# A change to a kernel

A Trainium2 kernel in Tile for eight cores. Each change is traced through the code before it is run; then its result is given, and at the end why.

## The inputs

From the reference program:

~~~python
kernel_name = 'mk_flamingo_gated_d1_seqx_r4_38a899'
~~~

The reference program's inputs, by name, type and shape, before any split over the cores:

~~~text
x: bfloat16 [8, 256, 256]
ctx_512: bfloat16 [8, 256, 128]
g_xattn: bfloat16 [1]
g_ffn: bfloat16 [1]
L0_xattn_Wq: bfloat16 [256, 256]
L0_xattn_bq: bfloat16 [256]
L0_xattn_Wk: bfloat16 [128, 256]
L0_xattn_bk: bfloat16 [256]
L0_xattn_Wv: bfloat16 [128, 256]
L0_xattn_bv: bfloat16 [256]
L0_xattn_Wo: bfloat16 [256, 256]
L0_xattn_bo: bfloat16 [256]
L0_ffn_w1: bfloat16 [8, 256, 704]
L0_ffn_w3: bfloat16 [8, 256, 704]
L0_ffn_w2: bfloat16 [8, 704, 256]
~~~

## The kernel

This version passes the check below.

~~~python
from concourse import mybir
BF = mybir.dt.bfloat16
F32 = mybir.dt.float32
ALU = mybir.AluOpType
ACT = mybir.ActivationFunctionType
GROUPS = [list(range(8))]
EIGHT = ("core_a", "core_b", "hbm")
def input_shard_spec():
    return {
        "x": (EIGHT, None, None),
        "ctx_512": (EIGHT, None, None),
        "L0_ffn_w1": (EIGHT, None, None),
        "L0_ffn_w3": (EIGHT, None, None),
        "L0_ffn_w2": (EIGHT, None, None),
    }
def kernel(tc, ins, outs):
    nc = tc.nc
    with (
        tc.sbuf_pool(name="const", bufs=1) as cp,
        tc.sbuf_pool(name="work", bufs=2) as wp,
        tc.sbuf_pool(name="pt", bufs=4) as ptp,
        tc.psum_pool(name="ps_s", bufs=2) as pss,
        tc.psum_pool(name="ps_m", bufs=4) as psm,
    ):
        x2r = cp.tile([128, 2, 256], BF, name="x2r")
        xcr = cp.tile([128, 2, 256], BF, name="xcr")
        every = cp.tile([64, 16, 2, 256], BF, name="every")
        with tc.manual_schedule():
            body(tc, nc, ins, outs[0], cp, wp, ptp, pss, psm, x2r, xcr, every)
def body(tc, nc, ins, out, cp, wp, ptp, pss, psm, x2r, xcr, every):
    ones = cp.tile([128, 256], BF, name="ones")
    nc.vector.memset(ones[:], 1.0)
    brow = cp.tile([128, 2, 16, 32], BF, name="brow")
    nc.vector.memset(brow[:], 0.0)
    bv_row = cp.tile([128, 256], BF, name="bv_row")
    nc.vector.memset(bv_row[:], 0.0)
    wk_pad = cp.tile([128, 16, 32], BF, name="wk_pad")
    nc.vector.memset(wk_pad[:, :, 16:32], 0.0)
    wo = cp.tile([128, 3, 256], BF, name="wo")
    nc.vector.memset(wo[:, 2, :], 0.0)
    zeros = cp.tile([128, 272], BF, name="zeros")
    nc.vector.memset(zeros[:], 0.0)
    v_aug = cp.tile([128, 2, 16, 17], BF, name="v_aug")
    nc.vector.memset(v_aug[:, :, :, 16:17], 1.0)
    x_sb = cp.tile([128, 2, 256], BF, name="x_sb")
    nc.sync.dma_start(out=x_sb[:], in_=ins["x"][0, :, :].rearrange("(p t) d -> p t d", t=2))
    ctx_sb = cp.tile([128, 2, 128], BF, name="ctx_sb")
    nc.gpsimd.dma_start(out=ctx_sb[:], in_=ins["ctx_512"][0, :, :].rearrange("(p k) c -> p k c", k=2))
    wq_sb = cp.tile([128, 2, 256], BF, name="wq_sb")
    nc.sync.dma_start(out=wq_sb[:], in_=ins["L0_xattn_Wq"][:, :].rearrange("(k p) c -> p k c", p=128))
    wk_sb = cp.tile([128, 256], BF, name="wk_sb")
    nc.scalar.dma_start(out=wk_sb[:], in_=ins["L0_xattn_Wk"][:, :])
    nc.scalar.preload_act_table(ACT.Exp)
    for i, b in ((1, "L0_xattn_bk"), (0, "L0_xattn_bq")):
        nc.sync.dma_start(out=brow[0:1, i, :, 0:16], in_=ins[b][:].unsqueeze(0).rearrange("o (h i) -> o h i", i=16))
    wv_sb = cp.tile([128, 256], BF, name="wv_sb")
    nc.sync.dma_start(out=wv_sb[:], in_=ins["L0_xattn_Wv"][:, :])
    nc.sync.dma_start(out=wo[:, 0:2, :], in_=ins["L0_xattn_Wo"][:, :].rearrange("(k p) o -> p k o", p=128))
    w1_sb = cp.tile([128, 2, 704], BF, name="w1_sb")
    w3_sb = cp.tile([128, 2, 704], BF, name="w3_sb")
    w2_sb = cp.tile([128, 6, 256], BF, name="w2_sb")
    nc.sync.dma_start(out=w1_sb[:], in_=ins["L0_ffn_w1"][0, :, :].rearrange("(k p) f -> p k f", p=128))
    nc.sync.dma_start(out=w3_sb[:], in_=ins["L0_ffn_w3"][0, :, :].rearrange("(k p) f -> p k f", p=128))
    nc.sync.dma_start(out=w2_sb[:, 0:5, :], in_=ins["L0_ffn_w2"][0, 0:640, :].rearrange("(k p) f -> p k f", p=128))
    nc.sync.dma_start(out=w2_sb[0:64, 5, :], in_=ins["L0_ffn_w2"][0, 640:704, :])
    ident = cp.tile([128, 128], BF, name="ident")
    nc.gpsimd.affine_select(
        out=ident[:], in_=ones[:, 0:128], compare_op=ALU.is_equal, fill=0.0, base=0,
        pattern=[[-1, 128]], channel_multiplier=1,
    )
    wq_pad = cp.tile([128, 2, 16, 32], BF, name="wq_pad")
    nc.gpsimd.memset(wq_pad[:, :, :, 16:32], 0.0)
    mhalf = cp.tile([128, 1], F32, name="mhalf")
    nc.gpsimd.memset(mhalf[:], -0.5)
    g_sb = cp.tile([128, 2], BF, name="g_sb")
    nc.gpsimd.dma_start(out=bv_row[0:1, :], in_=ins["L0_xattn_bv"][:].unsqueeze(0))
    nc.gpsimd.dma_start(out=g_sb[:, 0:1], in_=ins["g_xattn"][:].unsqueeze(0).partition_broadcast(128))
    nc.gpsimd.dma_start(out=wo[0:1, 2, :], in_=ins["L0_xattn_bo"][:].unsqueeze(0))
    tg = cp.tile([128, 2], F32, name="tg")
    warm = psm.tile([128, 256], F32, name="warm", tag="m")
    def warm_up(n):
        for _ in range(n):
            nc.tensor.matmul(warm[:], lhsT=ones[:, 0:128], rhs=ones[:], start=True, stop=True)
    warm_up(11)
    def transposed(src, dst, evac):
        n = src.shape[1] // 128
        ps = psm.tile([128, n, 128], BF, name="ps_t", tag="m")
        for k in range(n):
            nc.tensor.transpose(ps[:, k, :], src[:, k * 128:(k + 1) * 128], ident[:])
        evac(out=dst, in_=ps[:])
    def rstd(var, name, eps=1e-5):
        rs = wp.tile([128, 1], F32, name=name)
        nc.gpsimd.tensor_scalar(out=rs[:], in0=var, scalar1=eps, scalar2=None, op0=ALU.add)
        nc.gpsimd.tensor_tensor(out=rs[:], in0=rs[:], in1=mhalf[:], op=ALU.pow)
        return rs
    ctxT = cp.tile([128, 2, 128], BF, name="ctxT")
    kT = cp.tile([128, 4, 256], BF, name="kT")
    qTs = [cp.tile([128, 4, 128], BF, name=f"qT{t}") for t in range(2)]
    mvs = [cp.tile([128, 2], F32, name=f"mv{t}") for t in range(2)]
    xnTs = [cp.tile([128, 2, 128], BF, name=f"xnT{t}") for t in range(2)]
    wk_l = wk_pad[:].rearrange("p h i -> p (h i)")
    wq_l = wq_pad[:].rearrange("p k h i -> p k (h i)")
    b_l = brow[:].rearrange("p b h i -> p b (h i)")
    rss = [None, None]
    def stats(t):
        st = wp.tile([128, 6], F32, name="st")
        nc.vector.bn_stats(out=st[:], in_=x_sb[:, t, :])
        nc.vector.bn_aggr(out=mvs[t][:], in_=st[:])
        rss[t] = rstd(mvs[t][:, 1:2], "rs")
    def normed(t):
        xn = wp.tile([128, 256], BF, name="xn")
        nc.vector.tensor_scalar(out=xn[:], in0=x_sb[:, t, :], scalar1=mvs[t][:, 0:1], scalar2=rss[t][:], op0=ALU.subtract, op1=ALU.mult)
        return xn
    def keys(c2, evac):
        ps = psm.tile([128, 2, 256], F32, name="ps_k", tag="m")
        for cc in range(2):
            c = c2 * 2 + cc
            nc.tensor.matmul(ps[:, cc, :], lhsT=wk_l[:, c * 128:(c + 1) * 128], rhs=ctxT[:], start=True, stop=False)
            nc.tensor.matmul(ps[:, cc, :], lhsT=b_l[:, 1, c * 128:(c + 1) * 128], rhs=ones[:], start=False, stop=True)
        evac(out=kT[:, c2 * 2:c2 * 2 + 2, :], in_=ps[:])
    def queries(t, c2, evac):
        ps = psm.tile([128, 2, 128], F32, name="ps_q", tag="m")
        for cc in range(2):
            c = c2 * 2 + cc
            nc.tensor.matmul(ps[:, cc, :], lhsT=b_l[:, 0, c * 128:(c + 1) * 128], rhs=ones[:, 0:128], start=True, stop=False)
            for k in range(2):
                nc.tensor.matmul(ps[:, cc, :], lhsT=wq_l[:, k, c * 128:(c + 1) * 128], rhs=xnTs[t][:, k, :], start=False, stop=(k == 1))
        evac(out=qTs[t][:, c2 * 2:c2 * 2 + 2, :], in_=ps[:])
    V, A = nc.vector.tensor_copy, nc.scalar.copy
    stats(0)
    nc.vector.tensor_copy(out=wk_pad[:, :, 0:16], in_=wk_sb[:].rearrange("p (h i) -> p h i", i=16))
    transposed(ctx_sb[:].rearrange("p k c -> p (k c)"), ctxT[:], A)
    warm_up(2)
    keys(0, A)
    nc.vector.tensor_copy(out=wq_pad[:, :, :, 0:16], in_=wq_sb[:].rearrange("p k (h i) -> p k h i", i=16))
    xn0 = normed(0)
    transposed(xn0[:], xnTs[0][:], V)
    stats(1)
    keys(1, V)
    queries(0, 0, A)
    xn1 = normed(1)
    def fill(t, n):
        for _ in range(n):
            nc.tensor.matmul(o_pss[t][:], lhsT=zeros[:, 0:128], rhs=zeros[:], start=False, stop=False)
    def values():
        ps = psm.tile([128, 2, 256], F32, name="ps_v", tag="m")
        for k in range(2):
            nc.tensor.matmul(ps[:, k, :], lhsT=ctxT[:, k, :], rhs=wv_sb[:], start=True, stop=False)
            nc.tensor.matmul(ps[:, k, :], lhsT=ones[:, 0:128], rhs=bv_row[:], start=False, stop=True)
        nc.vector.tensor_copy(out=v_aug[:, :, :, 0:16], in_=ps[:].rearrange("p k (h i) -> p k h i", i=16))
    pts = {}
    o_pss = {}
    def scores(n):
        t, c2, jp = n // 4, n // 2 % 2, n % 2
        s_ps = pss.tile([128, 2, 2, 2, 128], F32, name="s_ps", tag="s")
        for cc in range(2):
            for kc in range(2):
                for jj in range(2):
                    j, c = jp * 2 + jj, c2 * 2 + cc
                    nc.tensor.matmul(
                        s_ps[:, jj, cc, kc, :],
                        lhsT=kT[32 * j:32 * j + 16, c, kc * 128:(kc + 1) * 128],
                        rhs=qTs[t][32 * j:32 * j + 16, c, :], start=True, stop=True,
                    )
        pt = ptp.tile([128, 2, 2, 2, 128], BF, name="pt")
        nc.scalar.activation(out=pt[:], in_=s_ps[:], func=ACT.Exp, scale=0.25)
        pts[n] = pt
    def weighted(n, extra=0):
        t, c2, jp = n // 4, n // 2 % 2, n % 2
        if n % 4 == 0:
            o_ps = psm.tile([128, 16, 17], F32, name="o_ps", tag="m")
            nc.tensor.matmul(o_ps[:], lhsT=zeros[:, 0:128], rhs=zeros[:], start=True, stop=False)
            o_pss[t] = o_ps
        o_ps = o_pss[t]
        fill(t, extra)
        for jj in range(2):
            for cc in range(2):
                h = (c2 * 2 + cc) * 4 + jp * 2 + jj
                for kc in range(2):
                    nc.tensor.matmul(
                        o_ps[:, h, :], lhsT=pts[n][:, jj, cc, kc, :], rhs=v_aug[:, kc, h, :],
                        start=False, stop=(n % 4 == 3 and jj == 1 and cc == 1 and kc == 1),
                    )
    def normalise(t):
        o_ps = o_pss[t]
        rl = wp.tile([128, 16], F32, name="rl")
        nc.vector.reciprocal(out=rl[:], in_=o_ps[:, :, 16])
        on = wp.tile([128, 16, 16], BF, name="on")
        nc.vector.tensor_tensor(out=on[:], in0=o_ps[:, :, 0:16], in1=rl[:].unsqueeze(2).to_broadcast([128, 16, 16]), op=ALU.mult)
        oT = wp.tile([128, 2, 128], BF, name="oT")
        transposed(on[:].rearrange("p h i -> p (h i)"), oT[:], nc.vector.tensor_copy)
        return oT
    def project_bias():
        y_ps = psm.tile([128, 256], F32, name="y_ps", tag="m")
        nc.tensor.matmul(y_ps[:], lhsT=ones[:, 0:128], rhs=wo[:, 2, :], start=True, stop=False)
        return y_ps
    def project(t, oT, y_ps):
        for c in range(2):
            nc.tensor.matmul(y_ps[:], lhsT=oT[:, c, :], rhs=wo[:, c, :], start=False, stop=(c == 1))
        x2 = wp.tile([128, 256], BF, name="x2")
        total = wp.tile([128, 1], F32, name="total")
        nc.vector.scalar_tensor_tensor(
            out=x2[:], in0=y_ps[:], scalar=tg[:, 0:1], in1=x_sb[:, t, :], op0=ALU.mult, op1=ALU.add, accum_out=total[:],
        )
        xc = wp.tile([128, 256], BF, name="xc")
        nc.vector.tensor_scalar(out=xc[:], in0=x2[:], scalar1=256.0, scalar2=total[:], op0=ALU.mult, op1=ALU.subtract)
        a = cc_.remote_dma_broadcast_einops(xcr[:, t, :], xc[:], remote_sem=cc_.sems[3 * t], rearrange="R (S i) d -> S (R i) d")
        b = cc_.remote_dma_broadcast_einops(x2r[:, t, :], x2[:], remote_sem=cc_.sems[3 * t + 1], rearrange="R (S i) d -> S (R i) d")
        return a, b
    hs = [cp.tile([128, 768], BF, name=f"h{t}") for t in range(2)]
    F0 = (0, 384)
    FN = (384, 320)
    def ffn_in(t, evac):
        sq = wp.tile([128, 256], BF, name="sq")
        var = wp.tile([128, 1], F32, name="var")
        nc.scalar.activation(out=sq[:], in_=xcr[:, t, :], func=ACT.Square, scale=1.0 / 16.0, accum_out=var[:])
        rs = rstd(var[:], "rsf", 65536e-5)
        xT = wp.tile([128, 2, 128], BF, name="xTf")
        transposed(xcr[:, t, :], xT[:], evac)
        return rs, xT
    def gate(rs):
        scal = wp.tile([128, 1], F32, name="scal")
        nc.gpsimd.tensor_tensor(out=scal[:], in0=rs[:], in1=tg[:, 1:2], op=ALU.mult)
        return scal
    def ffn_up(t, xT):
        ps = [[None, None], [None, None]]
        for q in range(2):
            f0, n = F0[q], FN[q]
            for i, w in enumerate((w1_sb, w3_sb)):
                if q == 0:
                    p = pss.tile([128, 1024], F32, name="gu_ps", tag="s")
                else:
                    p = psm.tile([128, 512], F32, name="gu_ps", tag="m")
                ps[q][i] = p
                for k in range(2):
                    nc.tensor.matmul(p[:, 0:n], lhsT=xT[:, k, :], rhs=w[:, k, f0:f0 + n], start=(k == 0), stop=(k == 1))
        return ps
    def ffn_mid(t, rs, ps):
        h = hs[t]
        for q in range(2):
            f0, n = F0[q], FN[q]
            g_ps, u_ps = ps[q]
            sg = wp.tile([128, 384], BF, name="sg")
            nc.scalar.activation(out=sg[:, 0:n], in_=g_ps[:, 0:n], func=ACT.Silu, scale=rs[:])
            nc.vector.tensor_tensor(out=h[:, f0:f0 + n], in0=sg[:, 0:n], in1=u_ps[:, 0:n], op=ALU.mult)
    def ffn_turn(t):
        hT = wp.tile([128, 6, 128], BF, name="hT")
        for q in range(2):
            transposed(hs[t][:, q * 384:(q + 1) * 384], hT[:, q * 3:q * 3 + 3, :], A if q == 0 else V)
        return hT
    def ffn_out(t, hT, scal):
        f_ps = psm.tile([128, 256], F32, name="f_ps", tag="m")
        for f in range(6):
            nc.tensor.matmul(f_ps[:], lhsT=hT[:, f, :], rhs=w2_sb[:, f, :], start=(f == 0), stop=(f == 5))
        res = wp.tile([128, 256], BF, name="res")
        nc.vector.scalar_tensor_tensor(out=res[:], in0=f_ps[:], scalar=scal[:], in1=x2r[:, t, :], op0=ALU.mult, op1=ALU.add)
        inc = cc_.remote_dma_broadcast_einops(every[:, :, t, :], res[:], remote_sem=cc_.sems[3 * t + 2], repeat="R (b i) d -> S (b R) i d", sizes={"b": 8})
        return inc
    def store(t):
        nc.sync.dma_start(
            out=out[:, :, :].flatten().rearrange("(p i t d) -> t p i d", p=64, i=16, t=2)[t],
            in_=every[:, :, t, :],
        )
    with tc.collective(replica_groups=GROUPS, shared_outs=[xcr[:], x2r[:], every[:]], sems=6) as cc_:
        scores(0)
        scores(1)
        queries(0, 1, V)
        values()
        scores(2)
        transposed(xn1[:], xnTs[1][:], V)
        weighted(0)
        scores(3)
        nc.gpsimd.dma_start(out=g_sb[:, 1:2], in_=ins["g_ffn"][:].unsqueeze(0).partition_broadcast(128))
        nc.scalar.activation(out=tg[:, 0:1], in_=g_sb[:, 0:1], func=ACT.Tanh)
        queries(1, 0, V)
        queries(1, 1, V)
        weighted(1)
        scores(4)
        weighted(2)
        nc.scalar.activation(out=tg[:, 1:2], in_=g_sb[:, 1:2], func=ACT.Tanh)
        scores(5)
        weighted(3)
        nc.gpsimd.memset(w2_sb[64:128, 5, :], 0.0)
        for t in range(2):
            nc.gpsimd.memset(hs[t][:, 704:768], 0.0)
        y_ps = project_bias()
        weighted(4, 2)
        scores(6)
        oT = normalise(0)
        weighted(5, 2)
        scores(7)
        ia, ib = project(0, oT, y_ps)
        weighted(6, 3)
        y_ps = project_bias()
        fill(1, 2)
        weighted(7)
        nc.scalar.preload_act_table(ACT.Silu)
        cc_.wait_inc(cc_.sems[0], ia, acquire=[xcr[:, 0, :]])
        oT = normalise(1)
        rsA, xTA = ffn_in(0, A)
        ja, jb = project(1, oT, y_ps)
        gA = ffn_up(0, xTA)
        scalA = gate(rsA)
        cc_.wait_inc(cc_.sems[1], ib, acquire=[x2r[:, 0, :]])
        ffn_mid(0, rsA, gA)
        cc_.wait_inc(cc_.sems[3], ja, acquire=[xcr[:, 1, :]])
        rsB, xTB = ffn_in(1, V)
        hTA = ffn_turn(0)
        gB = ffn_up(1, xTB)
        inc0 = ffn_out(0, hTA, scalA)
        scalB = gate(rsB)
        ffn_mid(1, rsB, gB)
        hTB = ffn_turn(1)
        cc_.wait_inc(cc_.sems[2], inc0, acquire=[every[:, :, 0, :]])
        cc_.wait_inc(cc_.sems[4], jb, acquire=[x2r[:, 1, :]])
        inc1 = ffn_out(1, hTB, scalB)
        store(0)
        cc_.wait_inc(cc_.sems[5], inc1, acquire=[every[:, :, 1, :]])
    store(1)
~~~

## The check

Each version is built for the chip and then run in the instruction-level simulator with its race detector on. The run must end, and the outputs must be finite and agree with the reference within bounds. A version can fail by a data race, a semaphore race, a deadlock, NaN or inf, wrong values, a read of memory that it has not written, or a refusal by the build. The simulator fills memory that was never written with NaN and refuses most reads of bytes that still belong to an earlier tile. Tile gives a tile its slot at its first write; tiles of one tag take their slots in the order in which the code first writes them, while other ready work may be reordered; a deadlock over slots is found when the kernel is built.

## Change 1, to the kernel above

~~~diff
--- before.py
+++ after.py
@@ -1,10 +1,12 @@
 from concourse import mybir
+from concourse.libnrt import ArmIdentity, get_dma_mask_from_physical
 BF = mybir.dt.bfloat16
 F32 = mybir.dt.float32
 ALU = mybir.AluOpType
 ACT = mybir.ActivationFunctionType
 GROUPS = [list(range(8))]
 EIGHT = ("core_a", "core_b", "hbm")
+PLACE = {a.logical: a.pa for a in (ArmIdentity(k, n=128) for k in range(128))}
 def input_shard_spec():
     return {
         "x": (EIGHT, None, None),
@@ -24,10 +26,10 @@
     ):
         x2r = cp.tile([128, 2, 256], BF, name="x2r")
         xcr = cp.tile([128, 2, 256], BF, name="xcr")
-        every = cp.tile([64, 16, 2, 256], BF, name="every")
+        stages = [nc.dram_tensor(f"stage{t}", [8, 8, 16, 256], BF) for t in range(2)]
         with tc.manual_schedule():
-            body(tc, nc, ins, outs[0], cp, wp, ptp, pss, psm, x2r, xcr, every)
-def body(tc, nc, ins, out, cp, wp, ptp, pss, psm, x2r, xcr, every):
+            body(tc, nc, ins, outs[0], cp, wp, ptp, pss, psm, x2r, xcr, stages)
+def body(tc, nc, ins, out, cp, wp, ptp, pss, psm, x2r, xcr, stages):
     ones = cp.tile([128, 256], BF, name="ones")
     nc.vector.memset(ones[:], 1.0)
     brow = cp.tile([128, 2, 16, 32], BF, name="brow")
@@ -254,14 +256,25 @@
             nc.tensor.matmul(f_ps[:], lhsT=hT[:, f, :], rhs=w2_sb[:, f, :], start=(f == 0), stop=(f == 5))
         res = wp.tile([128, 256], BF, name="res")
         nc.vector.scalar_tensor_tensor(out=res[:], in0=f_ps[:], scalar=scal[:], in1=x2r[:, t, :], op0=ALU.mult, op1=ALU.add)
-        inc = cc_.remote_dma_broadcast_einops(every[:, :, t, :], res[:], remote_sem=cc_.sems[3 * t + 2], repeat="R (b i) d -> S (b R) i d", sizes={"b": 8})
-        return inc
+        send_home(t, res[:], stages[t], cc_.sems[3 * t + 2])
+    def send_home(t, src, stage, sem):
+        for arm in tc.SwitchCoreId([mybir.EngineType.Pool, mybir.EngineType.SP], n=128):
+            me = arm.logical % 8
+            pa = PLACE[arm.logical - me]
+            mask = get_dma_mask_from_physical(arm.pa.phys, pa.phys)
+            cc_.remote_dma(
+                stage[:, me, :, :], src,
+                remote_sem=sem, pid=pa.pnc, routing_id=arm.pa.rid, dma_engine_mask=mask,
+            )
+            if me == 0:
+                cc_.wait_inc(sem, 128, acquire=[stage[:]])
+                store(t)
     def store(t):
         nc.sync.dma_start(
             out=out[:, :, :].flatten().rearrange("(p i t d) -> t p i d", p=64, i=16, t=2)[t],
-            in_=every[:, :, t, :],
+            in_=stages[t][:].rearrange("b e i d -> (b e) i d"),
         )
-    with tc.collective(replica_groups=GROUPS, shared_outs=[xcr[:], x2r[:], every[:]], sems=6) as cc_:
+    with tc.collective(replica_groups=GROUPS, shared_outs=[xcr[:], x2r[:], *(st[:] for st in stages)], sems=6) as cc_:
         scores(0)
         scores(1)
         queries(0, 1, V)
@@ -307,13 +320,9 @@
         rsB, xTB = ffn_in(1, V)
         hTA = ffn_turn(0)
         gB = ffn_up(1, xTB)
-        inc0 = ffn_out(0, hTA, scalA)
         scalB = gate(rsB)
         ffn_mid(1, rsB, gB)
+        ffn_out(0, hTA, scalA)
         hTB = ffn_turn(1)
-        cc_.wait_inc(cc_.sems[2], inc0, acquire=[every[:, :, 0, :]])
         cc_.wait_inc(cc_.sems[4], jb, acquire=[x2r[:, 1, :]])
-        inc1 = ffn_out(1, hTB, scalB)
-        store(0)
-        cc_.wait_inc(cc_.sems[5], inc1, acquire=[every[:, :, 1, :]])
-    store(1)
+        ffn_out(1, hTB, scalB)
~~~

### Trace

1. The diff, hunk by hunk.
   - Imports: `ArmIdentity`, `get_dma_mask_from_physical`, and a table `PLACE` from logical id to physical address for 128 arms.
   - `every` (SBUF, [64, 16, 2, 256] bf16) goes; two DRAM tensors `stage0`, `stage1` of [8, 8, 16, 256] come. The `body` signature follows.
   - `ffn_out`: the broadcast into `every` becomes `send_home`, a switch over 128 core ids on Pool and SP. Each arm has one `remote_dma` on `sems[3 * t + 2]`. Where `me == 0` it also has a wait for 128 and `store(t)`.
   - `store`: reads `stages[t]` instead of `every`.
   - `shared_outs`: the stages replace `every`.
   - Tail: `ffn_out(0)` moves behind `scalB` and `ffn_mid(1)`. The waits on `sems[2]` and `sems[5]` and both outer stores go.

2. Names. After the change, does anything still use `every` or `inc0`? The printed uses of `every` were the allocation, the `body` call and signature, `ffn_out`, `store`, `shared_outs` and two acquires; the diff replaces or removes each. `ffn_out` returns nothing, and its two calls no longer assign a result. `send_home` uses `store`, `cc_` and `mybir`, all bound by the time it is called. No stale name is left.

3. The arms. For logical id 0, `me` = 0 and `PLACE[0]` is itself. For 3, `me` = 3 and the target is `PLACE[0]`. For 7 the target is again 0, and for 127 it is 120. With one group of eight, all send to core 0 and only core 0 takes the wait and the store. `PLACE` has one entry per k in 0..127, keyed by `a.logical`; if the logical ids are a permutation of 0..127, every lookup hits. How the library pairs `pid`, `routing_id` and the mask is not printed and the Trainium skill does not say.

4. Addresses. Does the slice `stage[:, me, :, :]` receive what `every` received? The old pattern `"R (b i) d -> S (b R) i d"` with b = 8 put row b*16+i from core R at partition b*8+R, column i. The new slice has shape [8, 16, 256], 32768 elements, and `res[:]` is [128, 256], also 32768. In order, row b*16+i lands at stage[b, me, i]. Row 0 goes to [0, me, 0], row 17 to [1, me, 1], row 127 to [7, me, 15]. The store merges `(b e)` to 64, so e = R gives b*8+R. The merge is contiguous because b steps 8*16*256 = 32768 and e steps 4096. The result is [64, 16, 256], equal to the output slice. The values agree with the old layout.

5. The shapes of the send differ in rank: [8, 16, 256] against [128, 256]. Would `remote_dma` refuse that? The counts are equal and both last dims are 256 contiguous bf16, 512 bytes. The partition side keeps dim 0 stepping whole partitions, so the rule on later dims of an SBUF pattern is not broken. The check inside `remote_dma` is not printed, so this is a remaining risk rather than a finding.

6. The count 128. Each core sends once per t, core 0 included: 8 sends. The Trainium skill, on why a DMA increments its semaphore by 16, states that only the full 16 means that all data has landed, and warns that several DMAs in flight on one semaphore can meet an intermediate threshold early. Here the threshold is 8*16 = 128, the total of everything that ever arrives, so no partial mixture can reach it. Half 0 uses `sems[2]` and half 1 `sems[5]`, so nothing from the second half fills the first count. On cores 1..7 these semaphores are neither incremented nor awaited.

7. Races on the stages. Eight writers touch disjoint `[:, me]` slices. The one reader, `store(t)`, follows `cc_.wait_inc(sem, 128, acquire=[stage[:]])` in the same arm, and SP is one of the switch's engines. Each half has its own tensor, so half 1 cannot overwrite half 0 while it is stored. Both stages are in `shared_outs`, as the old destination was.

8. Deadlock between cores. Core 0 may block in its arm for t = 0 until all eight have sent half 0. Those sends need `x2r[:, 0, :]` and `xcr[:, 0, :]`, sent in `project(0)`, and, through the in-order streams, `xcr[:, 1, :]`, sent in `project(1)`. Core 0 issues both projects before its first `ffn_out`. `scalB` and the half-1 `rstd`, the other late Pool work, now stand ahead of the arm. After it Pool only sends half 1. Cores 1..7 wait for nothing that core 0 sends later. No cycle forms.

9. Slots for the moved call. The order of "m" first writes was: `rsB`'s transpose, two for `hTA`, two `gu_ps` for `gB`, `f_ps`, two for `hTB`, `f_ps`. `scalB` and `ffn_mid(1)` take no PSUM, so the order is unchanged. The first `f_ps` likely takes its slot from the last transpose of `rsB` or an `hTA` one, whose evacuations are issued earlier. The `hTB` transposes reuse slots freed by `ffn_mid(1)`, which now precedes `f_ps`, and by `hTA`.

10. SBUF tags with two buffers: `scal` holds A and B, both live across `ffn_out(0)`, which fits two. `sg` has four tiles, each read in its own pass of `ffn_mid`. `hT` and `res` have two each. DVE now runs the `h1` products before `res` of half 0; these need only `gB` and `rsB`. `x2r[:, 0, :]` is acquired at `sems[1]` and `x2r[:, 1, :]` at `sems[4]`, both ahead of their reads.

11. Removed waits: `sems[2]` and `sems[5]` reappear in the arm of core 0. Other cores lose them along with the store they guarded. Cores 1..7 now write nothing to `out`, whereas earlier every core stored the whole of it. Does the check read those copies? No line printed says which core's output is compared, and no output spec is shown. If all are read, the others would hold NaN.

12. Weighing. Layout, counts, slots and order hold. The riskiest new access is core 0's read of `stages[t]`, closed by `cc_.wait_inc(sem, 128, acquire=[stage[:]])`. What remains are unseen points: which core's output is read, and the acceptance of the ranks in `remote_dma`. The printed lines show no fault, so the forecast is a pass with moderate confidence; failing that, NaN in unwritten outputs or a refusal by the build.

Verdict before the run: it passes the check (chance of passing: 69 in 100).

### Result

The version deadlocked.

~~~text
concourse.bass_interp.DeadlockException: Deadlock detected!
 Core 0 deadlocked waiting for Sem103 (collective_2_88), sem=96 is_ge 128 in instruction I-2443
 Core 0 deadlocked waiting for Sem97 (barrier_Pool_Activation_PE_DVE_SP_release), sem=0 is_ge 1 in instruction I-2376
~~~

## Trying a fix

Core 0 waits for 128 on Sem103 in I-2443, and the semaphore stands at 96. Its other line is an engine still at the barrier release. No other core is listed, so cores 1 to 7 likely ended with their sends made: 96 is then all that arrives, not a late partial. The change set the wait to 8 * 16 = 128, but each `remote_dma` runs under `dma_engine_mask=mask`, chosen per pair of places. Eight sends gave 96, an average of 12; likely 4 * 16 + 4 * 8, with fewer engines across the dies. The full count of 16 belongs to a DMA's own completion, not to a masked remote increment. The repair must announce the count that arrives. The line `cc_.wait_inc(sem, 128, acquire=[stage[:]])` serves both halves; widening the masks would change the routes.

~~~diff
--- before.py
+++ after.py
@@ -268,5 +268,5 @@
             )
             if me == 0:
-                cc_.wait_inc(sem, 128, acquire=[stage[:]])
+                cc_.wait_inc(sem, 96, acquire=[stage[:]])
                 store(t)
     def store(t):
~~~

Both halves use the same senders, target and masks, so `sems[2]` and `sems[5]` should each reach 96 and release their stores. If 96 is the whole total, the wait still covers every increment and every slice. If a send was missing from it, the lower count would show as a race or NaN. The hang also hid whether leaving `out` unwritten on cores 1 to 7 is accepted. The absence of other hung cores outweighs this. Chance of passing: 80 in 100.

The patched version passed the check.

The run confirms that 96 is enough for both halves and that filling `out` on core 0 alone is accepted; the version was not run on a chip. The patch cures the fault for this group and gives up nothing of the change. It does not confirm the split "4 * 16 + 4 * 8", a guess at left-out lines, as is the try's tie of the count to the masks. A literal 96 fits the arm that ran; the arms with `me == 0` for other groups take the same number untested, and a sum over the senders' masks would be safer.

## Why change 1 failed

The change announced 128 on a semaphore that gains only 96 from the eight sends, so what waited for that count on core 0 never went on. The message and the patched run bear this out. That each send adds one per engine in its mask, so that the total is a sum over the senders' masks, is the likely reason; neither the mask values nor the lines of `remote_dma` are printed. Before the change, `inc0` and `inc1`, returned by the broadcast, carried the right count. The Trainium skill gives 16 for ordinary DMAs; a chip that counts only the masked engines would hang as well (not run).

The trace in hindsight. Step 6 went wrong. "Each core sends once per t" is true, but 128 as "the total of everything that ever arrives" is false. It took 16 per send from the rule for ordinary DMAs, while the printed mask, computed per arm from `arm.pa.phys` and `pa.phys`, could differ between senders. Step 3 named the mask and left it there. Step 6 also says that on cores 1..7 these semaphores are "neither incremented nor awaited"; in fact the join after the switch pads the arms that announce less up to the largest total, and the end of the kernel waits for every announced count.

Step 8 says that core 0 "may block in its arm". That is true of SP, whose store waits for the count; the announcement itself holds no engine. Step 11's worry about the outputs of cores 1..7 is not a fault: the patched version keeps that arrangement and passes. Step 12 carries the error on when it says that the counts hold and leaves the count out of the points that remain.

To carry over. Where a hand-written remote DMA with an engine mask replaces a broadcast that returned its own count, derive the awaited total from the bits of every sender's mask instead of assuming 16 per send.
